# Second layer: moving the up-projection bias from a rank-2 matmul into the ScalarE residual copy, with the down-bias rows padded to 128 partitions

A Trainium2 kernel in raw Bass, reviewed for correctness before it was run.

## The reference

~~~python
import numpy as np
import jax
import jax.numpy as jnp
def _softmax(x, axis=-1):
    return jax.nn.softmax(x, axis=axis)
def _gelu(x):
    return jax.nn.gelu(x, approximate=True)
def _silu(x):
    return jax.nn.silu(x)
def _sigmoid(x):
    return jax.nn.sigmoid(x)
def _layernorm(x, axis=-1, eps=1e-05):
    m = jnp.mean(x, axis=axis, keepdims=True)
    v = jnp.var(x, axis=axis, keepdims=True)
    return (x - m) / jnp.sqrt(v + eps)
def _scatter_add(tgt, idx, src, axis=0):
    return tgt.at[idx].add(src)
def _segment_sum(src, seg, n):
    return jax.ops.segment_sum(src, seg, n)
kernel_name = 'mk_cond_seq_d2_seqx_r4_d7c5d6'
def setup_inputs(seed: int=0):
    np.random.seed(seed)
    _w = jnp.asarray
    def _rec_inputs():
        import jax
        import jax.numpy as jnp
        _rk = jax.random.key(seed)
        x = 0.5 + 0.2887 * jax.random.normal(jax.random.fold_in(_rk, 1), (64, 64, 512), jnp.float32)
        _lenS = 64 - jax.random.randint(jax.random.fold_in(_rk, 7), (64,), 0, max(1, 64 // 4) + 1, jnp.int32)
        _lenS2 = 64 - jax.random.randint(jax.random.fold_in(_rk, 8), (64,), 0, max(1, 64 // 4) + 1, jnp.int32)
        itok_B_17_1546 = jax.random.randint(jax.random.fold_in(_rk, 12), (64,), 17, 1547, jnp.int32)
        itok_B_1_2 = jax.random.randint(jax.random.fold_in(_rk, 13), (64,), 1, 3, jnp.int32)
        return (x, itok_B_17_1546, itok_B_1_2, _lenS)
    x, itok_B_17_1546, itok_B_1_2, _lenS = _rec_inputs()
    def _L0_cond_setup():
        import jax, jax.numpy as jnp
        import numpy as np
        B, T, V = (8, 128, 512)
        H = 4 * V
        key = jax.random.key(seed)
        ks = jax.random.split(key, 16)
        s = lambda n: 1.0 / np.sqrt(n)
        inp = {'x': jax.random.uniform(ks[0], (B, T, V), dtype=jnp.float32), 'lens': jax.random.randint(ks[1], (B,), 1, T, dtype=jnp.int64), 'target_codes': jax.random.randint(ks[2], (B,), 0, V, dtype=jnp.int64), 'Wq': jax.random.normal(ks[3], (V, V), jnp.float32) * s(V), 'Wk': jax.random.normal(ks[4], (V, V), jnp.float32) * s(V), 'Wv': jax.random.normal(ks[5], (V, V), jnp.float32) * s(V), 'Wp': jax.random.normal(ks[6], (V, V), jnp.float32) * s(V), 'bp': jnp.zeros((V,), jnp.float32), 'cW1': jax.random.normal(ks[7], (V, H), jnp.float32) * s(V), 'cb1': jnp.zeros((H,), jnp.float32), 'cW2': jax.random.normal(ks[8], (H, V), jnp.float32) * s(H), 'cb2': jnp.zeros((V,), jnp.float32), 'mW1': jax.random.normal(ks[9], (2 * V, H), jnp.float32) * s(2 * V), 'mb1': jnp.zeros((H,), jnp.float32), 'mW2': jax.random.normal(ks[10], (H, V), jnp.float32) * s(H), 'mb2': jnp.zeros((V,), jnp.float32)}
        return inp
    _L0_cond_all = _L0_cond_setup()
    _L0_cond_in = {k: v for k, v in _L0_cond_all.items() if k in ('Wq', 'Wk', 'Wv', 'Wp', 'bp', 'cW1', 'cb1', 'cW2', 'cb2', 'mW1', 'mb1', 'mW2', 'mb2')}
    del _L0_cond_all
    def _L1_cond_setup():
        import jax, jax.numpy as jnp
        import numpy as np
        H = 512
        K = 256
        R = 3
        B = 8
        S = 512
        LN_EPS = 1e-05
        key = jax.random.key(seed)
        ks = jax.random.split(key, 8)
        sd_d = 1.0 / np.sqrt(H)
        sd_u = 1.0 / np.sqrt(K)
        return {'role': jax.random.randint(ks[0], (B,), 0, R), 'hidden_states': jax.random.normal(ks[1], (B, S, H), dtype=jnp.float32), 'W_down': jax.random.uniform(ks[2], (R, H, K), jnp.float32, -sd_d, sd_d), 'b_down': jax.random.uniform(ks[3], (R, K), jnp.float32, -sd_d, sd_d), 'W_up': jax.random.uniform(ks[4], (R, K, H), jnp.float32, -sd_u, sd_u), 'b_up': jax.random.uniform(ks[5], (R, H), jnp.float32, -sd_u, sd_u), 'gamma': jnp.ones((R, H), jnp.float32), 'beta': jnp.zeros((R, H), jnp.float32)}
    _L1_cond_all = _L1_cond_setup()
    _L1_cond_in = {k: v for k, v in _L1_cond_all.items() if k in ('W_down', 'b_down', 'W_up', 'b_up', 'gamma', 'beta')}
    del _L1_cond_all
    return {'x': x, 'itok_B_17_1546': itok_B_17_1546, 'itok_B_1_2': itok_B_1_2, '_lenS': _lenS, 'L0_cond_Wq': _L0_cond_in['Wq'], 'L0_cond_Wk': _L0_cond_in['Wk'], 'L0_cond_Wv': _L0_cond_in['Wv'], 'L0_cond_Wp': _L0_cond_in['Wp'], 'L0_cond_bp': _L0_cond_in['bp'], 'L0_cond_cW1': _L0_cond_in['cW1'], 'L0_cond_cb1': _L0_cond_in['cb1'], 'L0_cond_cW2': _L0_cond_in['cW2'], 'L0_cond_cb2': _L0_cond_in['cb2'], 'L0_cond_mW1': _L0_cond_in['mW1'], 'L0_cond_mb1': _L0_cond_in['mb1'], 'L0_cond_mW2': _L0_cond_in['mW2'], 'L0_cond_mb2': _L0_cond_in['mb2'], 'L1_cond_W_down': _L1_cond_in['W_down'], 'L1_cond_b_down': _L1_cond_in['b_down'], 'L1_cond_W_up': _L1_cond_in['W_up'], 'L1_cond_b_up': _L1_cond_in['b_up'], 'L1_cond_gamma': _L1_cond_in['gamma'], 'L1_cond_beta': _L1_cond_in['beta']}
def reference(x, itok_B_17_1546, itok_B_1_2, _lenS, L0_cond_Wq, L0_cond_Wk, L0_cond_Wv, L0_cond_Wp, L0_cond_bp, L0_cond_cW1, L0_cond_cb1, L0_cond_cW2, L0_cond_cb2, L0_cond_mW1, L0_cond_mb1, L0_cond_mW2, L0_cond_mb2, L1_cond_W_down, L1_cond_b_down, L1_cond_W_up, L1_cond_b_up, L1_cond_gamma, L1_cond_beta):
    import jax
    import jax.numpy as jnp
    def _L0_cond_ref(x, lens, target_codes, Wq, Wk, Wv, Wp, bp, cW1, cb1, cW2, cb2, mW1, mb1, mW2, mb2):
        import jax, jax.numpy as jnp
        import numpy as np
        B, T, V = (8, 128, 512)
        H = 4 * V
        scale = V ** (-0.5)
        q = x @ Wq
        k = x @ Wk
        v = x @ Wv
        attn = jnp.einsum('btd,bTd->btT', q, k) * scale
        attn = jax.nn.softmax(attn, axis=-1)
        attn_out = jnp.einsum('btT,bTd->btd', attn, v) @ Wp + bp
        target_embed = jax.nn.one_hot(target_codes, V, dtype=x.dtype)[:, None, :]
        cms_out = jax.nn.gelu(attn_out @ cW1 + cb1, approximate=False) @ cW2 + cb2
        cms_out = cms_out + target_embed
        concat = jnp.concatenate([attn_out, cms_out], axis=-1)
        modifier = jax.nn.gelu(concat @ mW1 + mb1, approximate=False) @ mW2 + mb2
        out = jnp.clip(x + cms_out + modifier, 0.0, 1.0)
        return out
    def _L1_cond_ref(role, hidden_states, W_down, b_down, W_up, b_up, gamma, beta):
        import jax, jax.numpy as jnp
        import numpy as np
        H = 512
        K = 256
        R = 3
        B = 8
        S = 512
        LN_EPS = 1e-05
        h = jnp.einsum('bsh,bhk->bsk', hidden_states, W_down[role]) + b_down[role][:, None, :]
        h = jax.nn.gelu(h, approximate=False)
        u = jnp.einsum('bsk,bkh->bsh', h, W_up[role]) + b_up[role][:, None, :]
        y = hidden_states + u
        mean = jnp.mean(y, axis=-1, keepdims=True)
        var = jnp.mean(jnp.square(y - mean), axis=-1, keepdims=True)
        yn = (y - mean) * jax.lax.rsqrt(var + LN_EPS)
        return yn * gamma[role][:, None, :] + beta[role][:, None, :]
    x = _L0_cond_ref(x, _lenS, itok_B_17_1546, L0_cond_Wq, L0_cond_Wk, L0_cond_Wv, L0_cond_Wp, L0_cond_bp, L0_cond_cW1, L0_cond_cb1, L0_cond_cW2, L0_cond_cb2, L0_cond_mW1, L0_cond_mb1, L0_cond_mW2, L0_cond_mb2)
    x = _L1_cond_ref(itok_B_1_2, x, L1_cond_W_down, L1_cond_b_down, L1_cond_W_up, L1_cond_b_up, L1_cond_gamma, L1_cond_beta)
    return x
_drawn_inputs = setup_inputs
def setup_inputs(seed=0):
    import zlib
    import numpy as np
    out = dict(_drawn_inputs(seed))
    spreads = {'L0_cond_bp': (0.0, 0.1),
     'L0_cond_cb1': (0.0, 0.1),
     'L0_cond_cb2': (0.0, 0.1),
     'L0_cond_mb1': (0.0, 0.1),
     'L0_cond_mb2': (0.0, 0.1),
     'L1_cond_gamma': (1.0, 0.2),
     'L1_cond_beta': (0.0, 0.1)}
    factors = {'L0_cond_Wq': 5.584, 'L0_cond_Wk': 5.547, 'L1_cond_b_down': 2.712}
    for name, (base, spread) in spreads.items():
        noise = np.random.default_rng([zlib.crc32(name.encode()), seed]).standard_normal(out[name].shape)
        drawn = base * np.exp(spread * noise) if base else spread * noise
        out[name] = jnp.asarray(drawn.astype(out[name].dtype))
    for name, factor in factors.items():
        out[name] = (out[name] * factor).astype(out[name].dtype)
    return out
~~~

## The kernel before

This version passed the check below.

Parts that the change does not touch are left out, as marked.

~~~python
from contextlib import ExitStack
import concourse.bass as bass
from concourse import mybir
P = 128
F32 = mybir.dt.float32
F32R = mybir.dt.float32r
I32 = mybir.dt.int32
ALU = mybir.AluOpType
ACT = mybir.ActivationFunctionType
AX_X = mybir.AxisListType.X
B, S, D = 64, 64, 512
H = 4 * D
R, KD = 3, 256
TOK = 512
NT = B * S // TOK
BT = TOK // S
DC = D // P
JH = H // P
NP = TOK // P
SCALE = float(D) ** -0.5
LN_EPS = 1e-5
W1_STAGE, W1_RING, W2_RING = 4, 8, 2
W1_AHEAD = 4
QT, QA, QC, QM = DC, DC, JH, 2 * JH
Q_PRE = QT + QA + QC
Q_ITER = QT + QM + QA + QC
G_PRE = DC + DC + JH
G_ITER = DC + JH + DC + JH
LATE = B - BT
NG = 2 * R
NPAIR = B // 2 + 2 * (R // 2)
NSLOT = 2 * NPAIR
UNROLL = 4
LOOPS = (NPAIR - 3) // UNROLL
CB1, MB1, BP, CB2, MB2 = 0, JH, 2 * JH, 2 * JH + DC, 2 * JH + 2 * DC
NBIAS = 2 * JH + 3 * DC
def program(nc, xT, xk, w1c, w1m, w2c, w2m, wqT, wkT, wvT, wp, bias, target, role,
            wd, wu, bd, bu, gamma, beta, out):
    wa_dram = nc.dram_tensor("wa_blocks", (2 * DC, P, D), F32).ap()
    z_dram = nc.dram_tensor("z_by_batch", (B, P, DC * S), F32).ap()
    ctx = ExitStack()
    with ctx:
        def sb(name, shape, dt=F32, on=ctx):
            return on.enter_context(nc.sbuf_tensor(name, shape, dt))
        def sem(name):
            return ctx.enter_context(nc.semaphore(name))
        def f32(ap):
            return ap.bitcast(F32)
        def hl(name, shape, on=ctx):
            return sb(name + "_hi", shape, F32R, on), sb(name + "_lo", shape, F32R, on)
        bias_sb = sb("bias_sb", [P, NBIAS])
        ident = sb("ident", [P, P])
        iota_p = sb("iota_p", [P, DC])
        iota_f = sb("iota_f", [P, NSLOT])
        ohb = sb("ohb", [P, DC, B])
        first_t = sb("first_t", [1, NPAIR], I32)
        second_t = sb("second_t", [1, NPAIR], I32)
        role_t = sb("role_t", [1, NPAIR], I32)
        brow = sb("brow", [2, R, KD + D], F32R)
        mhalf = sb("mhalf", [P, 1])
        ones2f = sb("ones2f", [2, P])
        ones2 = sb("ones2", [2, P], F32R)
        early = ExitStack()
        x_st = sb("x_st", [P, DC, TOK], on=early)
        x_hl = sb("x_hi_lo", [P, 2, DC, TOK], F32R, early)
        x_hi, x_lo = x_hl[:, 0], x_hl[:, 1]
        xk_st = sb("xk_st", [P, 2, D], on=early)
        xk_hi, xk_lo = hl("xk", [P, D], early)
        t_hi, t_lo = hl("t", [P, DC, TOK], early)
        y_hi, y_lo = hl("y", [P, DC, TOK], early)
        with ExitStack() as tile0:
            role_i = sb("role_i", [B, 1], I32, tile0)
            role_f = sb("role_f", [B, 1], on=tile0)
            batch_f = sb("batch_f", [B, 3], on=tile0)
            group_f = sb("group_f", [B, 1], on=tile0)
            onehot = sb("onehot", [B, NG], on=tile0)
            before = sb("before", [B, B], on=tile0)
            ones = sb("ones", [B, B], on=tile0)
            even = sb("even", [B, B // 2], on=tile0)
            flags = sb("flags", [B, B // 2], on=tile0)
            half = sb("half", [B, NG], on=tile0)
            start = sb("start", [B, NG], on=tile0)
            rank_r = sb("rank_r", [B, NG], on=tile0)
            rank = sb("rank", [B, 1], on=tile0)
            slot1 = sb("slot1", [B, NSLOT], on=tile0)
            slots = sb("slots", [1, 3, NPAIR, 2], on=tile0)
            empty = sb("empty", [1, NPAIR, 2], on=tile0)
            fill = sb("fill", [1, 3, NPAIR], on=tile0)
            pick = sb("pick", [1, 3, NPAIR], on=tile0)
            rows_f = sb("rows_f", [R, KD + D], on=tile0)
            rows_hi, rows_lo = hl("rows", [R, KD + D], tile0)
            wv_st = sb("wv_st", [P, DC, D], on=tile0)
        main = ExitStack()
        cf = sb("cf", [P, DC, TOK], on=main)
        zt = sb("zt", [P, 2, TOK], on=main)
        h_hi, h_lo = hl("h", [P, 2, TOK], main)
        w2_hi, w2_lo = hl("w2", [P, W2_RING, D], main)
        w2_st = sb("w2_st", [P, W2_RING, D], on=main)
        w1_st = sb("w1_st", [P, W1_STAGE, D], on=main)
        w1_hi, w1_lo = hl("w1", [P, W1_RING, D], main)
        a_hi, a_lo = hl("a", [P, DC, TOK], main)
        c_hi, c_lo = hl("c", [P, DC, TOK], main)
        xr = sb("xr", [P, DC, TOK], on=main)
        zb = sb("zb", [P, BT, DC, S], on=main)
        hf = sb("hf", [P, 2, TOK], on=main)
        mx = sb("mx", [P, 1], on=main)
# ... lines 107 to 137 left out
        def bank(name):
            return ctx.enter_context(nc.psum_tensor(name, [P, 512], F32))
# ... lines 140 to 165 left out
        s_mm, s_sum, mx_s, nmx_s, exp_s = sem("scores_mm"), sem("scores_summed"), sem("row_max"), sem("neg_max"), sem("exp_done")
        rinv_s, pn_s = sem("row_inverse"), sem("p_normalised")
        pt_mm, pt_hi_s, pt_lo_s = sem("pt_mm"), sem("pt_hi_ready"), sem("pt_lo_ready")
        y_mm, y_sum, y_hi_s, y_lo_s = sem("y_mm"), sem("y_summed"), sem("y_hi_ready"), sem("y_lo_ready")
        cf_s, c_hi_s, c_lo_s = sem("cms_f32"), sem("cms_hi_ready"), sem("cms_lo_ready")
        xr_loaded, xr_sum = sem("xr_loaded"), sem("xr_summed")
        zt_s, z_ready, z_stored = sem("z_unclipped"), sem("z_ready"), sem("z_stored")
        const_in, const_s, pool_c = sem("constants_loaded"), sem("dve_constants"), sem("pool_constants")
        ohb_s, zero_p = sem("onehot_bias"), sem("p_exp_zeroed")
        qk_loaded = [sem(f"wq_wk_loaded{k}") for k in range(DC)]
        wv_loaded, wp_loaded = sem("wv_loaded"), sem("wp_loaded")
        qw_hi, qw_lo = sem("projection_hi"), sem("projection_lo")
        wa_mm, wa_out, wa_stored = sem("product_mm"), sem("product_out"), sem("product_stored")
        sort_in, sort_v, sort_mm, sorted_s = sem("roles_loaded"), sem("sort_vector"), sem("sort_mm"), sem("order_ready")
        l1_loaded, l1_hi, l1_lo = [sem("down_loaded"), sem("up_loaded")], sem("adapter_hi"), sem("adapter_lo")
        rows_loaded = sem("bias_rows_loaded")
        row_hi, row_lo, row_in = sem("bias_row_hi"), sem("bias_row_lo"), sem("bias_row_moved")
        gb_loaded, ones_s, mhalf_s = sem("gamma_beta_loaded"), sem("ones_ready"), sem("minus_half")
        zl = [sem(f"z_loaded{k}") for k in range(4)]
        zh_s, zl_s = sem("z_hi_split"), sem("z_lo_split")
        d_mm, gelu_s, ht_mm, ht_hi_s, ht_lo_s = sem("down_mm"), sem("gelu_done"), sem("ht_mm"), sem("ht_hi_ready"), sem("ht_lo_ready")
        u_mm, st_s, mv_s, ve_s = sem("up_mm"), sem("stats"), sem("mean_var"), sem("var_eps")
        rstd_s, yg_s, yo_s = sem("rstd"), sem("times_gamma"), sem("row_ready")
        a_stored = [sem(f"first_stored{k}") for k in range(UNROLL)]
        b_stored = [sem(f"second_stored{k}") for k in range(UNROLL)]
        zb_rows = zb[:].rearrange("p b c s -> p (b c s)").rearrange("p (k n) -> p k n", k=DC)
        def bcol(col):
            return bias_sb[:, col:col + 1]
        block = ctx.enter_context(nc.Block())
        @block.sync
        def _(sp):
            for k in range(DC):
                sp.dma_start(xr[:, k, :], wqT[:, k, :]).then_inc(qk_loaded[k], 16)
                sp.dma_start(zb_rows[:, k, :], wkT[:, k, :]).then_inc(qk_loaded[k], 16)
            sp.dma_start(x_st[:], xT[0]).then_inc(x0_loaded, 16)
            sp.dma_start(wv_st[:], wvT).then_inc(wv_loaded, 16)
            sp.dma_start(role_i[:], role).then_inc(sort_in, 16)
            sp.dma_start(bias_sb[:], bias).then_inc(const_in, 16)
            sp.dma_start(tgt_i[:], target.to_broadcast([P, B])).then_inc(const_in, 16)
            sp.wait_ge(qw_lo, 2 * DC)
            sp.dma_start(zb_rows, wp).then_inc(wp_loaded, 16)
            sp.wait_ge(row_lo, 1)
            for r in range(R):
                sp.dma_start(f32(brow[0:1, r, :]), f32(rows_hi[r:r + 1, :])).then_inc(row_in, 16)
                sp.dma_start(f32(brow[1:2, r, :]), f32(rows_lo[r:r + 1, :])).then_inc(row_in, 16)
            for k in range(2):
                sp.wait_ge(wa_out, DC * (k + 1))
                sp.dma_start(wa_dram[k * DC:(k + 1) * DC].rearrange("j p n -> p j n"), w1_st[:]).then_inc(wa_stored, 16)
            sp.wait_ge(wa_stored, 32)
            def load_w1(q, k, src, reuse=True):
                if reuse:
                    sp.wait_ge(w1_lo_s, q - (W1_STAGE - 1))
                sp.dma_start(w1_st[:, k % W1_STAGE, :], src).then_inc(w1_loaded[k % W1_STAGE], 16)
            def load_w2(n, k, src, reuse=True):
                if reuse:
                    sp.wait_ge(w2_lo_s, n - (W2_RING - 1))
                sp.dma_start(w2_st[:, k % W2_RING, :], src).then_inc(w2_loaded[k % W2_RING], 16)
            def head(q, n_end, src, w2_last, w2_next):
                for c in range(W1_AHEAD):
                    load_w1(q + c, c, src[c])
# ... lines 226 to 258 left out
            n_end = n + JH
            def load_z(n, slot):
                for k, table in enumerate((first_t, second_t)):
                    b = sp.value_load(table[0:1, bass.ds(n, 1)], min_val=0, max_val=B - 1)
                    sp.dma_start(zs[:, slot, k, :, :].rearrange("p c s -> p (c s)"),
                                 z_dram[bass.ds(b, 1)].rearrange("o p f -> (o p) f")).then_inc(zl[slot], 16)
            def store_second(n, u):
                b = sp.value_load(second_t[0:1, bass.ds(n, 1)], min_val=0, max_val=B - 1)
                dst = out[bass.ds(b, 1)].rearrange("o s d -> (o s) d")
                sp.wait_ge(a_stored[u % UNROLL], (n - u % UNROLL) * (16 // UNROLL) + 16)
                sp.dma_start(dst, yo[S:2 * S, u % UNROLL, :]).then_inc(b_stored[u % UNROLL], 16)
            sp.wait_ge(sorted_s, 3)
            sp.wait_ge(z_stored, (NT - 1) * 16)
            sp.wait_ge(xr_sum, NT * DC)
# ... lines 273 to 279 left out
            for n in range(2):
                sp.wait_ge(zl_s, n + 1)
                load_z(n + 4, n)
            def unit(m, u, load):
                if load:
                    sp.wait_ge(zl_s, m + 3)
                    load_z(m + 6, (u + 2) % 4)
                if not isinstance(m, int) or m:
                    store_second(m - 1, u + UNROLL - 1)
            sp.wait_ge(z_stored, NT * 16)
            unit(0, 0, True)
            sp_loops = (NPAIR - 7) // UNROLL
            with sp.Fori(0, sp_loops) as k:
                for u in range(UNROLL):
                    unit(k * UNROLL + (u + 1), u + 1, True)
            for m in range(sp_loops * UNROLL + 1, NPAIR):
                unit(m, m, m + 6 < NPAIR)
            store_second(NPAIR - 1, NPAIR - 1)
            for u in range(UNROLL):
                sp.wait_ge(b_stored[u], 16 * ((NPAIR - 1 - u) // UNROLL + 1))
        @block.gpsimd
        def _(pool):
            pool.dma_start(rows_f[:, 0:KD], bd).then_inc(rows_loaded, 16)
            pool.dma_start(rows_f[:, KD:KD + D], bu).then_inc(rows_loaded, 16)
            nc.gpsimd.memset(ident[:], 0.0).then_inc(pool_c, 1)
            nc.gpsimd.memset(before[:], 1.0).then_inc(pool_c, 1)
            nc.gpsimd.memset(mhalf[:], -0.5).then_inc(mhalf_s, 1)
            pool.wait_ge(pool_c, 2)
            pool.wait_ge(mhalf_s, 1)
            nc.gpsimd.affine_select(out=ident[:], in_=ident[:], compare_op=ALU.not_equal, fill=1.0,
                                    base=0, pattern=[[-1, P]], channel_multiplier=1).then_inc(pool_c, 1)
            nc.gpsimd.affine_select(out=before[:], in_=before[:], compare_op=ALU.is_gt, fill=0.0,
                                    base=0, pattern=[[1, B]], channel_multiplier=-1).then_inc(pool_c, 1)
            nc.gpsimd.iota(iota_p[:], pattern=[[P, DC]], base=0, channel_multiplier=1,
                           allow_small_or_imprecise_dtypes=True).then_inc(pool_c, 1)
            nc.gpsimd.iota(iota_f[:], pattern=[[1, NSLOT]], base=0, channel_multiplier=0,
                           allow_small_or_imprecise_dtypes=True).then_inc(pool_c, 1)
            nc.gpsimd.iota(even[:], pattern=[[2, B // 2]], base=0, channel_multiplier=0,
                           allow_small_or_imprecise_dtypes=True).then_inc(pool_c, 1)
# ... lines 319 to 328 left out
            with pool.Fori(0, NT - 1) as i:
# ... lines 330 to 333 left out
                nxt = (i + 2) % NT
                pool.dma_start(x_st[:], xT[bass.ds(nxt, 1)].rearrange("o p c n -> (o p) c n")).then_inc(x_loaded, 16)
                pool.wait_ge(z_ready, i * DC + DC)
                pool.dma_start(z_dram[bass.ds(i * BT, BT)].rearrange("b p f -> p b f"),
                               zb[:].rearrange("p b c s -> p b (c s)")).then_inc(z_stored, 16)
                pool.wait_ge(z_stored, i * 16 + 16)
                pool.dma_start(xr[:], xT[bass.ds(i + 1, 1)].rearrange("o p c n -> (o p) c n")).then_inc(xr_loaded, 16)
            pool.wait_ge(x_lo_s, (NT + 1) * DC)
            pool.dma_start(l1_st[:], wd.rearrange("p r k n -> p r (k n)")).then_inc(l1_loaded[0], 16)
# ... lines 343 to 345 left out
            pool.dma_start(z_dram[(NT - 1) * BT:NT * BT].rearrange("b p f -> p b f"),
                           zb[:].rearrange("p b c s -> p b (c s)")).then_inc(z_stored, 16)
            def inverse_std(n, slot):
                pool.wait_ge(ve_s, n + 1)
                nc.gpsimd.tensor_tensor(rstd[:, slot:slot + 1], veps[:, slot:slot + 1], mhalf[:],
# ... lines 351 to 369 left out
        def _(act):
            for k in range(DC):
                act.wait_ge(qk_loaded[k], 32)
                nc.scalar.copy(t_hi[:, k, :], xr[:, k, :]).then_inc(qw_hi, 1)
                nc.scalar.copy(y_hi[:, k, :], zb_rows[:, k, :]).then_inc(qw_hi, 1)
            def product(m):
                act.wait_ge(wa_mm, m + 1)
# ... lines 377 to 382 left out
            def split_w1(q, k):
                if isinstance(q, int) and q < 2 * DC:
                    act.wait_ge(wa_out, DC if q < DC else 2 * DC)
                else:
                    act.wait_ge(w1_loaded[k % W1_STAGE], (q - 2 * DC - k % W1_STAGE) * (16 // W1_STAGE) + 16)
                nc.scalar.copy(w1_hi[:, k % W1_RING, :], w1_st[:, k % W1_STAGE, :]).then_inc(w1_hi_s, 1)
            def split_w2(n, k):
                act.wait_ge(w2_loaded[k % W2_RING], (n - k % W2_RING) * (16 // W2_RING) + 16)
                act.wait_ge(acc_mm, n - 1)
                nc.scalar.copy(w2_hi[:, k % W2_RING, :], w2_st[:, k % W2_RING, :]).then_inc(w2_hi_s, 1)
            def split_x(t, c):
                if isinstance(t, int) and t == 0:
                    act.wait_ge(x0_loaded, 16)
                else:
                    act.wait_ge(x_loaded, t * 16)
                nc.scalar.copy(x_hi[:, c, :], x_st[:, c, :]).then_inc(x_hi_s, 1)
            def softmax(m):
                act.wait_ge(nmx_s, m + 1)
                for k in range(2):
                    r = slice(k * S, (k + 1) * S)
                    ins = nc.scalar.activation(pe_[r, r], s_sb[r, :], ACT.Exp, bias=nmx[r, :], scale=SCALE,
                                               accum_out=rs[r, :])
                ins.then_inc(exp_s, 1)
            def split_xk(m, p):
                act.wait_ge(xk_loaded[p % 2], (m - p % 2) * 8 + 16)
                nc.scalar.copy(xk_hi[:], xk_st[:, p % 2, :]).then_inc(xk_hi_s, 1)
            def split_pt(m, bank):
                act.wait_ge(pt_mm, m + 1)
                nc.scalar.copy(pt_hl[:, 0], pt_part(bank)).then_inc(pt_hi_s, 1)
            def split_y(m, p, h):
                act.wait_ge(y_sum, m * 2 + h + 1)
                nc.scalar.copy(y_hi[:, 2 * h:2 * h + 2, p * P:(p + 1) * P], y_sb[:, 2 * h:2 * h + 2]).then_inc(y_hi_s, 1)
            def attention(m, s):
                p = s // 4
# ... lines 417 to 424 left out
            def stage_a(g, q, pos):
                for c in range(DC):
                    act.wait_ge(h_mm, g + c + 1)
                    nc.scalar.activation(a_hi[:, c, :], hb[c % 2][:], ACT.Identity,
                                         bias=bcol(BP + c)).then_inc(h_hi_s, 1)
                    split_w1(q + c + W1_AHEAD, pos + c + W1_AHEAD)
            def gelu(g, j, col):
# ... lines 432 to 434 left out
                nc.scalar.activation(hf[:, j % 2, :], hb[j % 2][:], ACT.Gelu,
                                     bias=bcol(col + j)).then_inc(h_hi_s, 1)
            def stage_c(g, q, pos, n, x_next):
                for j in range(JH):
# ... lines 439 to 441 left out
                    if 4 <= j < 4 + DC:
                        split_x(x_next, j - 4)
            def stage_m(g, q, pos, n, pair, last=False):
                for j in range(JH):
                    for k in (2 * j, 2 * j + 1):
# ... lines 447 to 450 left out
                        split_w2(n + j + 1, j + 1)
                    if pair is not None:
                        attention(pair, j)
                    if last:
                        split_l1(j)
                        if j >= JH - 2:
                            split_z(j - (JH - 2), j - (JH - 2))
            def split_l1(j):
                for load, w, j0 in ((0, wd_hi, 4), (1, wu_hi, 10)):
                    if j0 <= j < j0 + R:
                        act.wait_ge(l1_loaded[load], 16)
                        nc.scalar.copy(w[:, j - j0].rearrange("p k n -> p (k n)"), l1_st[:, j - j0, :]).then_inc(l1_hi, 1)
            def split_z(n, u):
                if isinstance(n, int) and n < 2:
                    act.wait_ge(l1_lo, 2 * R)
                slot = u % 4
                act.wait_ge(zl[slot], (n - slot) * 8 + 32)
                src = zs[:, slot].rearrange("p k c s -> p c k s")
                nc.scalar.copy(z_hi[:, u % 2].rearrange("p c (k s) -> p c k s", k=2), src)
                nc.scalar.copy(zf[:, slot].rearrange("p c (k s) -> p c k s", k=2), src).then_inc(zh_s, 1)
            def cms_hi(t):
                for c in range(DC):
                    act.wait_ge(cf_s, t * DC + c + 1)
                    nc.scalar.copy(c_hi[:, c, :], cf[:, c, :]).then_inc(c_hi_s, 1)
            for c in range(DC):
                split_x(0, c)
            for m in (1, 3):
                product(m)
            for k in range(DC):
                split_w1(k, k)
            act.wait_ge(wv_loaded, 16)
            for c in range(DC):
                act.wait_ge(h_mm, c + 1)
                nc.scalar.copy(t_hi[:, c, :], hb[c % 2][:]).then_inc(h_hi_s, 1)
                if c == 0:
                    act.wait_ge(wp_loaded, 16)
                nc.scalar.copy(a_hi[:, c, :], wv_st[:, c, :]).then_inc(qw_hi, 1)
                nc.scalar.copy(c_hi[:, c, :], zb_rows[:, c, :]).then_inc(qw_hi, 1)
            act.wait_ge(zero_p, 1)
            softmax(0)
# ... lines 491 to 507 left out
            act.wait_ge(w2_loaded[0], 16)
            nc.scalar.copy(w2_hi[:, 0, :], w2_st[:, 0, :]).then_inc(w2_hi_s, 1)
            for j in range(JH):
                split_w1(QT + QA + j + W1_AHEAD, j + W1_AHEAD)
                gelu(2 * DC, j, CB1)
                if j == 0:
                    act.wait_ge(w2_loaded[1], 16)
                    nc.scalar.copy(w2_hi[:, 1, :], w2_st[:, 1, :]).then_inc(w2_hi_s, 1)
                else:
                    split_w2(j + 1, j + 1)
                if 4 <= j < 4 + DC:
                    split_x(1, j - 4)
            with act.Fori(0, NT - 1) as i:
# ... lines 521 to 523 left out
                for c in range(DC):
                    for e in ((), (0, 1), (2,), (3,))[c]:
                        act.wait_ge(cf_s, i * DC + e + 1)
                        nc.scalar.copy(c_hi[:, e, :], cf[:, e, :]).then_inc(c_hi_s, 1)
                    act.wait_ge(h_mm, g + c + 1)
                    nc.scalar.copy(t_hi[:, c, :], hb[c % 2][:]).then_inc(h_hi_s, 1)
                    split_w1(q + c + W1_AHEAD, c + W1_AHEAD)
                stage_m(g + DC, q + QT, QT, n, i * NP + NP)
# ... lines 532 to 535 left out
            stage_m(g, q, 0, n, None, last=True)
            def gelu_pair(n, slot):
                act.wait_ge(d_mm, n + 1)
                nc.scalar.activation(hs[:, slot, :], d_ps[slot][:, 0:KD], ACT.Gelu).then_inc(gelu_s, 1)
            def unit(n, u, z, d):
                act.wait_ge(ht_mm, n + 1)
                nc.scalar.copy(ht_hi[:, u % 2, :], ht_ps[u % 2][:, 0:KD]).then_inc(ht_hi_s, 1)
                if z:
                    split_z(n + 2, u + 2)
# ... lines 545 to 555 left out
        def _(dve):
            nc.vector.memset(pe_[:], 0.0).then_inc(zero_p, 1)
            nc.vector.memset(ones[:], 1.0).then_inc(const_s, 1)
            dve.wait_ge(pool_c, 7)
            def split_projection(n, lo, hi, src):
                dve.wait_ge(qw_hi, n + 1)
                nc.vector.tensor_tensor(lo, src, f32(hi), ALU.subtract).then_inc(qw_lo, 1)
            nc.vector.memset(ones2f[:], 1.0).then_inc(ones_s, 1)
            dve.wait_ge(ones_s, 1)
            nc.vector.tensor_copy(ones2[:], ones2f[:]).then_inc(ones_s, 1)
            for k in range(DC):
                split_projection(2 * k, t_lo[:, k, :], t_hi[:, k, :], xr[:, k, :])
# ... lines 568 to 647 left out
            def split_xk(m, p):
                dve.wait_ge(xk_hi_s, m + 1)
                nc.vector.tensor_tensor(xk_lo[:], xk_st[:, p % 2, :], f32(xk_hi[:]),
                                        ALU.subtract).then_inc(xk_lo_s, 1)
            def split_pt(m, bank):
                dve.wait_ge(pt_hi_s, m + 1)
                nc.vector.tensor_tensor(pt_hl[:, 1], pt_part(bank), f32(pt_hl[:, 0]), ALU.subtract).then_inc(pt_lo_s, 1)
            def sum_y(m, h, bank):
                dve.wait_ge(y_mm, m * 2 + h + 1)
                nc.vector.reduce_sum(y_sb[:, 2 * h:2 * h + 2], y_parts(bank).rearrange("p c h n -> p c n h"),
                                     AX_X).then_inc(y_sum, 1)
            def split_y(m, p, h):
                dve.wait_ge(y_hi_s, m * 2 + h + 1)
                half = (slice(None), slice(2 * h, 2 * h + 2), slice(p * P, (p + 1) * P))
                nc.vector.tensor_tensor(y_lo[half], y_sb[:, 2 * h:2 * h + 2], f32(y_hi[half]),
                                        ALU.subtract).then_inc(y_lo_s, 1)
            def attention(m, s):
                p = s // 4
# ... lines 666 to 675 left out
            def t_lo_half(g, c):
                dve.wait_ge(h_hi_s, g + c + 1)
                nc.vector.tensor_tensor(t_lo[:, c, :], hb[c % 2][:], f32(t_hi[:, c, :]),
                                        ALU.subtract).then_inc(h_lo_s, 1)
            def stage_a(g, q, pos, between=None):
                for c in range(DC):
                    dve.wait_ge(h_hi_s, g + c + 1)
                    nc.vector.scalar_tensor_tensor(out=a_lo[:, c, :], in0=hb[c % 2][:], scalar=bcol(BP + c),
                                                   in1=f32(a_hi[:, c, :]), op0=ALU.add,
                                                   op1=ALU.subtract).then_inc(h_lo_s, 1)
                    split_w1(q + c + W1_AHEAD, pos + c + W1_AHEAD)
                    if between:
                        between(c)
            def h_lo_half(g, j):
                dve.wait_ge(h_hi_s, g + j + 1)
                nc.vector.tensor_tensor(h_lo[:, j % 2, :], hf[:, j % 2, :], f32(h_hi[:, j % 2, :]),
                                        ALU.subtract).then_inc(h_lo_s, 1)
            def stage_c(g, q, pos, n, x_next, more={}, t=None):
                for j in range(JH):
# ... lines 695 to 704 left out
                    if j in more:
                        more[j]()
            def stage_m(g, q, pos, n, t, pair, last=False):
                for j in range(JH):
                    for k in (2 * j, 2 * j + 1):
# ... lines 710 to 719 left out
                        attention(pair, j)
                    if last:
                        split_l1(j)
                        if j >= JH - 2:
                            split_z(j - (JH - 2), j - (JH - 2))
            def split_l1(j):
                for w_hi, w_lo, j0, at in ((wd_hi, wd_lo, 4, 0), (wu_hi, wu_lo, 10, R)):
                    if j0 <= j < j0 + R:
                        r = j - j0
                        dve.wait_ge(l1_hi, at + r + 1)
                        nc.vector.tensor_tensor(w_lo[:, r].rearrange("p k n -> p (k n)"), l1_st[:, r, :],
                                                f32(w_hi[:, r]).rearrange("p k n -> p (k n)"),
                                                ALU.subtract).then_inc(l1_lo, 1)
            def split_z(n, u):
                dve.wait_ge(zh_s, n + 1)
                nc.vector.tensor_tensor(z_lo[:, u % 2], zf[:, u % 4], f32(z_hi[:, u % 2]), ALU.subtract).then_inc(zl_s, 1)
            def batches(ap):
                return ap.rearrange("p (b s) -> p b s", s=S)
            def cms_f32(t, c, n_end):
                if c == 0:
                    dve.wait_ge(acc_mm, n_end)
                oh = ohb[:, c, bass.ds(t * BT, BT)]
                nc.vector.tensor_tensor(batches(cf[:, c, :]), batches(acc[c][:]),
                                        oh.unsqueeze(2).to_broadcast([P, BT, S]),
                                        ALU.add).then_inc(cf_s, 1)
            def add_x(t, c):
                dve.wait_ge(cf_s, t * DC + c + 1)
                dve.wait_ge(xr_loaded, t * 16 + 16)
                nc.vector.tensor_tensor(xr[:, c, :], xr[:, c, :], cf[:, c, :], ALU.add).then_inc(xr_sum, 1)
            def cms_lo(t, c):
                dve.wait_ge(c_hi_s, t * DC + c + 1)
                nc.vector.tensor_tensor(c_lo[:, c, :], cf[:, c, :], f32(c_hi[:, c, :]),
                                        ALU.subtract).then_inc(c_lo_s, 1)
            def z_sum(t, c, n_end):
                if c == 0:
                    dve.wait_ge(acc_mm, n_end)
                    dve.wait_ge(xr_sum, t * DC + DC)
                if c >= 2:
                    dve.wait_ge(z_ready, t * DC + c - 1)
                nc.vector.scalar_tensor_tensor(out=zt[:, c % 2, :], in0=acc[c][:], scalar=bcol(MB2 + c),
                                               in1=xr[:, c, :], op0=ALU.add, op1=ALU.add).then_inc(zt_s, 1)
            def z_clip(t, c):
                dve.wait_ge(zt_s, t * DC + c + 1)
                nc.vector.tensor_scalar(zb[:, :, c, :], batches(zt[:, c % 2, :]), 0.0, 1.0,
                                        ALU.max, ALU.min).then_inc(z_ready, 1)
            def z_chunk(t, c, n_end):
                z_sum(t, c, n_end)
                z_clip(t, c)
            for c in range(DC):
                split_x(0, c)
            dve.wait_ge(rows_loaded, 32)
            nc.vector.tensor_copy(rows_hi[:], rows_f[:]).then_inc(row_hi, 1)
            dve.wait_ge(row_hi, 1)
            nc.vector.tensor_tensor(rows_lo[:], rows_f[:], f32(rows_hi[:]), ALU.subtract).then_inc(row_lo, 1)
            for m in (0, 2):
                product(m)
            for k in range(DC):
                split_w1(k, k)
            for c in range(DC):
                t_lo_half(0, c)
                split_projection(2 * DC + 2 * c, a_lo[:, c, :], a_hi[:, c, :], wv_st[:, c, :])
                split_projection(2 * DC + 2 * c + 1, c_lo[:, c, :], c_hi[:, c, :], zb_rows[:, c, :])
            row_max(0, s_banks0[0])
            normalise_p(0)
            for p in range(NP):
                split_pt(p, s_banks0[p % 2])
# ... lines 786 to 844 left out
            def stats(n, u):
                dve.wait_ge(u_mm, n + 1)
                nc.vector.bn_stats(st6[:], u_ps[u % 4][:]).then_inc(st_s, 1)
            def moments(n, slot):
                nc.vector.bn_aggr(mv[:, slot], st6[:]).then_inc(mv_s, 1)
                dve.wait_ge(mv_s, n + 1)
                nc.vector.tensor_scalar(veps[:, slot:slot + 1], mv[:, slot, 1:2], LN_EPS, None, ALU.add).then_inc(ve_s, 1)
            def of_role(table, r):
                return table[:, bass.ds(r, 1), :].rearrange("p o d -> p (o d)")
            def centre(n, u, r):
                nc.vector.scalar_tensor_tensor(out=yg[:, u % 2, :], in0=u_ps[u % 4][:], scalar=mv[:, u % 2, 0:1],
                                               in1=of_role(gam, r), op0=ALU.subtract, op1=ALU.mult).then_inc(yg_s, 1)
            def scale_shift(n, u, r, reuse):
                if reuse:
# ... lines 859 to 900 left out
        def _(pe):
# ... lines 902 to 907 left out
            ALL = slice(0, TOK)
# ... lines 909 to 978 left out
            def values(m, h, bank):
# ... lines 980 to 987 left out
                for c in range(2):
                    cols = slice((2 * h + c) * P, (2 * h + c + 1) * P)
                    nc.tensor.matmul(wide[:, c], xk_hi[:, cols], pt_hl[:], start=True, stop=False)
                    ins = nc.tensor.matmul(wide[:, c, 1], xk_lo[:, cols], pt_hl[:, 0], start=False, stop=True)
                ins.then_inc(y_mm, 1)
            def attention(m, s, before_second_layer):
                p = s // 4
# ... lines 995 to 1004 left out
            def stage_c(g, free, more={}):
                for j in range(JH):
# ... lines 1007 to 1009 left out
                    if j in more:
                        more[j]()
            def stage_m(g, pos, t, pair, flush=None):
                pe.wait_ge(h_lo_s, g - 1)
                half_step(pos, 0, 0, (a_hi, a_lo), True, False)
# ... lines 1015 to 1072 left out
                stage_c(ga + DC, (zt_s, i * DC + DC))
            g = (NT - 1) * G_ITER + G_PRE
            stage_m(g, 0, NT - 1, None, flush=lambda: second_layer(g, JH - 1))
            second_layer(g + JH, JH - 1)
            pe.wait_ge(l1_lo, 2 * R)
            pe.wait_ge(ones_s, 2)
            pe.wait_ge(row_in, 2 * R * 16)
            def pair_role(n):
                return pe.value_load(role_t[0:1, bass.ds(n, 1)], min_val=0, max_val=R - 1)
            def rows(ap, r):
                return ap[:, bass.ds(r, 1)].rearrange("p o n -> p (o n)")
            def down(n, u):
                r = pair_role(n)
                pe.wait_ge(zl_s, n + 1)
                ps = d_ps[u % 2][:, 0:KD]
                nc.tensor.matmul(ps, ones2[:], rows(brow[:, :, 0:KD], r), start=True, stop=False)
                for k in range(DC):
                    w = [rows(half[:, :, k, :], r) for half in (wd_hi, wd_lo)]
                    ins = mm3(ps, (z_hi[:, u % 2, k, :], z_lo[:, u % 2, k, :]), w, False, k == DC - 1)
                ins.then_inc(d_mm, 1)
            def turn(n, u):
                r = pair_role(n)
                pe.wait_ge(gelu_s, n + 1)
                for k in range(KD // P):
                    ins = nc.tensor.transpose(ht_ps[u % 2][:, k * P:(k + 1) * P], hs[:, u % 2, k * P:(k + 1) * P],
                                              ident[:])
                ins.then_inc(ht_mm, 1)
                ps = u_ps[u % 4]
                if isinstance(n, int) and n < 4:
                    pe.wait_ge(zt_s, (NT - 1) * DC + n + 1)
                else:
                    pe.wait_ge(yg_s, n - 3)
                nc.tensor.matmul(ps[:], ones2[:], rows(brow[:, :, KD:KD + D], r), start=True, stop=False)
                for k in range(DC):
                    nc.tensor.matmul(ps[:, k * P:(k + 1) * P], zf[:, u % 4, k, :], ident[:], start=False,
                                     stop=False, is_transpose=True)
                return r
            def up(n, u, r):
                pe.wait_ge(ht_lo_s, n + 1)
                for k in range(KD // P):
                    w = [rows(half[:, :, k, :], r) for half in (wu_hi, wu_lo)]
                    cols = slice(k * P, (k + 1) * P)
                    ins = mm3(u_ps[u % 4][:], (ht_hi[:, u % 2, cols], ht_lo[:, u % 2, cols]), w, False,
                              k == KD // P - 1)
                ins.then_inc(u_mm, 1)
            def unit(n, u, d):
                r = turn(n, u)
                if d:
                    down(n + 1, u + 1)
                up(n, u, r)
# ... lines 1123 to 1131 left out
def kernel(**inputs):
# ... lines 1133 to 1135 left out
    a = {k.removeprefix("L0_cond_").removeprefix("L1_cond_"): np.asarray(v) for k, v in inputs.items()}
    def rows(w):
        return w.reshape(-1, P, w.shape[-1]).transpose(1, 0, 2)
    def blocks(w):
# ... lines 1140 to 1165 left out
    args = [nc.dram_tensor(n, v.shape, mybir.dt.from_np(v.dtype), kind="ExternalInput").ap() for n, v in arrays.items()]
    out = nc.dram_tensor("out", (B, S, D), F32, kind="ExternalOutput").ap()
# ... lines 1168 to 1171 left out
~~~

## The change

The up bias no longer enters `u_ps` through a matmul of `ones2` with `brow`. ScalarE adds it while it makes the residual copy `zf`, as a per-partition bias column picked by the pair's role from a new table `bucol`, and the first PE transpose of `zf` opens the accumulation group. VectorE forms `z_lo` straight from `zs`, so the down projection need not wait for `zf`, and PE waits for `zf` through a new semaphore. The remaining down-bias rows become a full 128-row operand, zero below row 1.

~~~diff
--- before.py
+++ after.py
@@ -55,12 +55,13 @@
         ohb = sb("ohb", [P, DC, B])
         first_t = sb("first_t", [1, NPAIR], I32)
         second_t = sb("second_t", [1, NPAIR], I32)
         role_t = sb("role_t", [1, NPAIR], I32)
-        brow = sb("brow", [2, R, KD + D], F32R)
+        brow = sb("brow", [P, R, KD], F32R)
+        bucol = sb("bucol", [P, R, DC])
         mhalf = sb("mhalf", [P, 1])
-        ones2f = sb("ones2f", [2, P])
-        ones2 = sb("ones2", [2, P], F32R)
+        ones2f = sb("ones2f", [P, P])
+        ones2 = sb("ones2", [P, P], F32R)
         early = ExitStack()
         x_st = sb("x_st", [P, DC, TOK], on=early)
         x_hl = sb("x_hi_lo", [P, 2, DC, TOK], F32R, early)
         x_hi, x_lo = x_hl[:, 0], x_hl[:, 1]
@@ -86,10 +87,10 @@
             slots = sb("slots", [1, 3, NPAIR, 2], on=tile0)
             empty = sb("empty", [1, NPAIR, 2], on=tile0)
             fill = sb("fill", [1, 3, NPAIR], on=tile0)
             pick = sb("pick", [1, 3, NPAIR], on=tile0)
-            rows_f = sb("rows_f", [R, KD + D], on=tile0)
-            rows_hi, rows_lo = hl("rows", [R, KD + D], tile0)
+            rows_f = sb("rows_f", [R, KD], on=tile0)
+            rows_hi, rows_lo = hl("rows", [R, KD], tile0)
             wv_st = sb("wv_st", [P, DC, D], on=tile0)
         main = ExitStack()
         cf = sb("cf", [P, DC, TOK], on=main)
         zt = sb("zt", [P, 2, TOK], on=main)
@@ -177,13 +178,13 @@
         qw_hi, qw_lo = sem("projection_hi"), sem("projection_lo")
         wa_mm, wa_out, wa_stored = sem("product_mm"), sem("product_out"), sem("product_stored")
         sort_in, sort_v, sort_mm, sorted_s = sem("roles_loaded"), sem("sort_vector"), sem("sort_mm"), sem("order_ready")
         l1_loaded, l1_hi, l1_lo = [sem("down_loaded"), sem("up_loaded")], sem("adapter_hi"), sem("adapter_lo")
-        rows_loaded = sem("bias_rows_loaded")
+        rows_loaded, brow_zero, bu_loaded = sem("bias_rows_loaded"), sem("bias_rows_zeroed"), sem("up_bias_loaded")
         row_hi, row_lo, row_in = sem("bias_row_hi"), sem("bias_row_lo"), sem("bias_row_moved")
         gb_loaded, ones_s, mhalf_s = sem("gamma_beta_loaded"), sem("ones_ready"), sem("minus_half")
         zl = [sem(f"z_loaded{k}") for k in range(4)]
-        zh_s, zl_s = sem("z_hi_split"), sem("z_lo_split")
+        zh_s, zl_s, zf_s = sem("z_hi_split"), sem("z_lo_split"), sem("z_plus_bias")
         d_mm, gelu_s, ht_mm, ht_hi_s, ht_lo_s = sem("down_mm"), sem("gelu_done"), sem("ht_mm"), sem("ht_hi_ready"), sem("ht_lo_ready")
         u_mm, st_s, mv_s, ve_s = sem("up_mm"), sem("stats"), sem("mean_var"), sem("var_eps")
         rstd_s, yg_s, yo_s = sem("rstd"), sem("times_gamma"), sem("row_ready")
         a_stored = [sem(f"first_stored{k}") for k in range(UNROLL)]
@@ -200,12 +201,16 @@
             sp.dma_start(x_st[:], xT[0]).then_inc(x0_loaded, 16)
             sp.dma_start(wv_st[:], wvT).then_inc(wv_loaded, 16)
             sp.dma_start(role_i[:], role).then_inc(sort_in, 16)
             sp.dma_start(bias_sb[:], bias).then_inc(const_in, 16)
+            with nc.allow_non_contiguous_dma("a table of 12 columns, once"):
+                for r in range(R):
+                    sp.dma_start(bucol[:, r, :], bu[0, r].rearrange("(c p) -> p c", p=P)).then_inc(bu_loaded, 16)
             sp.dma_start(tgt_i[:], target.to_broadcast([P, B])).then_inc(const_in, 16)
             sp.wait_ge(qw_lo, 2 * DC)
             sp.dma_start(zb_rows, wp).then_inc(wp_loaded, 16)
             sp.wait_ge(row_lo, 1)
+            sp.wait_ge(brow_zero, 1)
             for r in range(R):
                 sp.dma_start(f32(brow[0:1, r, :]), f32(rows_hi[r:r + 1, :])).then_inc(row_in, 16)
                 sp.dma_start(f32(brow[1:2, r, :]), f32(rows_lo[r:r + 1, :])).then_inc(row_in, 16)
             for k in range(2):
@@ -299,9 +304,9 @@
                 sp.wait_ge(b_stored[u], 16 * ((NPAIR - 1 - u) // UNROLL + 1))
         @block.gpsimd
         def _(pool):
             pool.dma_start(rows_f[:, 0:KD], bd).then_inc(rows_loaded, 16)
-            pool.dma_start(rows_f[:, KD:KD + D], bu).then_inc(rows_loaded, 16)
+            nc.gpsimd.memset(f32(brow[:]), 0.0).then_inc(brow_zero, 1)
             nc.gpsimd.memset(ident[:], 0.0).then_inc(pool_c, 1)
             nc.gpsimd.memset(before[:], 1.0).then_inc(pool_c, 1)
             nc.gpsimd.memset(mhalf[:], -0.5).then_inc(mhalf_s, 1)
             pool.wait_ge(pool_c, 2)
@@ -462,13 +467,19 @@
                         nc.scalar.copy(w[:, j - j0].rearrange("p k n -> p (k n)"), l1_st[:, j - j0, :]).then_inc(l1_hi, 1)
             def split_z(n, u):
                 if isinstance(n, int) and n < 2:
                     act.wait_ge(l1_lo, 2 * R)
+                    act.wait_ge(bu_loaded, 16 * R)
+                    act.wait_ge(sorted_s, 3)
                 slot = u % 4
                 act.wait_ge(zl[slot], (n - slot) * 8 + 32)
                 src = zs[:, slot].rearrange("p k c s -> p c k s")
-                nc.scalar.copy(z_hi[:, u % 2].rearrange("p c (k s) -> p c k s", k=2), src)
-                nc.scalar.copy(zf[:, slot].rearrange("p c (k s) -> p c k s", k=2), src).then_inc(zh_s, 1)
+                nc.scalar.copy(z_hi[:, u % 2].rearrange("p c (k s) -> p c k s", k=2), src).then_inc(zh_s, 1)
+                r = act.value_load(role_t[0:1, bass.ds(n, 1)], min_val=0, max_val=R - 1)
+                for c in range(DC):
+                    ins = nc.scalar.activation(zf[:, slot, c, :].rearrange("p (k s) -> p k s", k=2), src[:, c],
+                                               ACT.Identity, bias=bucol[:, bass.ds(r, 1), c])
+                ins.then_inc(zf_s, 1)
             def cms_hi(t):
                 for c in range(DC):
                     act.wait_ge(cf_s, t * DC + c + 1)
                     nc.scalar.copy(c_hi[:, c, :], cf[:, c, :]).then_inc(c_hi_s, 1)
@@ -731,9 +742,13 @@
                                                 f32(w_hi[:, r]).rearrange("p k n -> p (k n)"),
                                                 ALU.subtract).then_inc(l1_lo, 1)
             def split_z(n, u):
                 dve.wait_ge(zh_s, n + 1)
-                nc.vector.tensor_tensor(z_lo[:, u % 2], zf[:, u % 4], f32(z_hi[:, u % 2]), ALU.subtract).then_inc(zl_s, 1)
+                pair = (slice(None), u % 2)
+                nc.vector.tensor_tensor(z_lo[pair].rearrange("p c (k s) -> p c k s", k=2),
+                                        zs[:, u % 4].rearrange("p k c s -> p c k s"),
+                                        f32(z_hi[pair]).rearrange("p c (k s) -> p c k s", k=2),
+                                        ALU.subtract).then_inc(zl_s, 1)
             def batches(ap):
                 return ap.rearrange("p (b s) -> p b s", s=S)
             def cms_f32(t, c, n_end):
                 if c == 0:
@@ -766,9 +781,9 @@
                 z_sum(t, c, n_end)
                 z_clip(t, c)
             for c in range(DC):
                 split_x(0, c)
-            dve.wait_ge(rows_loaded, 32)
+            dve.wait_ge(rows_loaded, 16)
             nc.vector.tensor_copy(rows_hi[:], rows_f[:]).then_inc(row_hi, 1)
             dve.wait_ge(row_hi, 1)
             nc.vector.tensor_tensor(rows_lo[:], rows_f[:], f32(rows_hi[:]), ALU.subtract).then_inc(row_lo, 1)
             for m in (0, 2):
@@ -1084,9 +1099,9 @@
             def down(n, u):
                 r = pair_role(n)
                 pe.wait_ge(zl_s, n + 1)
                 ps = d_ps[u % 2][:, 0:KD]
-                nc.tensor.matmul(ps, ones2[:], rows(brow[:, :, 0:KD], r), start=True, stop=False)
+                nc.tensor.matmul(ps, ones2[:], rows(brow[:], r), start=True, stop=False)
                 for k in range(DC):
                     w = [rows(half[:, :, k, :], r) for half in (wd_hi, wd_lo)]
                     ins = mm3(ps, (z_hi[:, u % 2, k, :], z_lo[:, u % 2, k, :]), w, False, k == DC - 1)
                 ins.then_inc(d_mm, 1)
@@ -1101,11 +1116,11 @@
                 if isinstance(n, int) and n < 4:
                     pe.wait_ge(zt_s, (NT - 1) * DC + n + 1)
                 else:
                     pe.wait_ge(yg_s, n - 3)
-                nc.tensor.matmul(ps[:], ones2[:], rows(brow[:, :, KD:KD + D], r), start=True, stop=False)
+                pe.wait_ge(zf_s, n + 1)
                 for k in range(DC):
-                    nc.tensor.matmul(ps[:, k * P:(k + 1) * P], zf[:, u % 4, k, :], ident[:], start=False,
+                    nc.tensor.matmul(ps[:, k * P:(k + 1) * P], zf[:, u % 4, k, :], ident[:], start=k == 0,
                                      stop=False, is_transpose=True)
                 return r
             def up(n, u, r):
                 pe.wait_ge(ht_lo_s, n + 1)
~~~

## The check

The check is the build for the chip, then a run in the instruction-level simulator with its race detector on. The run must end, and the outputs must be finite and agree with the reference within bounds. The ways it can end:

A. it passes
B. a data race: two accesses to the same memory (SBUF, PSUM or DRAM) that nothing orders, a PSUM bank conflict among them
C. a semaphore race: a wait that different increments can meet, or an increment or clear that is not ordered with a wait and can change what the wait sees
D. deadlock or hang: instructions wait on each other for ever, whether the build finds the cycle, the simulator stops, or the run times out
E. NaN or inf turns up in an output or on the way
F. wrong values: finite, but they differ from the reference by more than the check allows
G. a read of memory that was never written or still holds another tile's data, or an access out of bounds
H. the build refuses the kernel: no space, an operand or instruction that the hardware rules do not allow, or a check of the builder such as low-precision accumulation
I. the chip stops the program with an error

## The review, before the run

**`zs`, the DMA landing buffer (least trust).** SP writes it in `load_z`, slot n % 4, through `zl[slot]`. SP reuses a slot after `sp.wait_ge(zl_s, n + 1)` then `load_z(n + 4, n)`, and in `unit` after `sp.wait_ge(zl_s, m + 3)` then `load_z(m + 6, (u + 2) % 4)`. The change touches neither wait.

Before, ScalarE made both copies out of `zs` and only the second carried `.then_inc(zh_s, 1)`. VectorE waited on `zh_s` and then raised `zl_s`. So `zl_s >= n + 1` covered every read of the slot.

Now `zh_s` rises on the `z_hi` copy alone. ScalarE then does a `value_load` and four `activation` calls that still read `src`, a view of `zs[:, slot]`. They signal only `zf_s`, and only PE waits on `zf_s`.

Trace n = 0:
- ScalarE copies `z_hi` and `zh_s` becomes 1.
- VectorE subtracts, reading `zs` slot 0, and `zl_s` becomes 1.
- SP passes `wait_ge(zl_s, 1)` and issues `load_z(4, 0)` into slot 0.
- Nothing on that chain includes the four activations of n = 0.

In steady state, `load_z(m + 6)` and the activations of pair m + 2 share slot (m + 2) % 4. SP's earlier `a_stored` waits concern pair m − 2 and do not cover them. By the ScalarE page's costs four short activations take over a microsecond, and one 512-element subtract takes less. DMA latency may keep the values right, but no semaphore orders this read before the write. A wait on `zf_s` in SP is missing.

**`zf`.** ScalarE writes it and PE reads it after `pe.wait_ge(zf_s, n + 1)`. ScalarE rewrites slot (n + 2) % 4 after `ht_mm >= n + 1`, which lies behind pair n − 2's transposes in PE order. VectorE no longer reads it. Safe.

**`z_hi`, `z_lo`.** Two slots, with the same guards as before. The new subtract has three free dims per operand (c, k, s), with matching shapes. Safe.

**`u_ps`.** The transpose with `start=k == 0` clears the bank's bits. The transposes for k = 1..3 overwrite their own columns, and `mm3` adds with no start. The PSUM page says fp32 transposes set the bits. The waits on `zt_s` and `yg_s` still precede the group. Safe.

**`brow`.** GpSimd zeroes it, SP waits `brow_zero` before the row DMAs, and PE waits `row_in` for 96 = 6 × 16. Rows 2 to 127 are zero, so the all-ones 128-row operand gives hi + lo. Safe.

**`bucol`, `role_t`.** Three DMAs add 48 to `bu_loaded`, and ScalarE waits `16 * R` = 48. It also waits `sorted_s` 3 before its `value_load`. `rows_loaded` falls to 16 for one DMA. Safe.

**Semaphores and liveness.** `zh_s`, `zl_s` and `zf_s` each rise once per pair, with one producer each. ScalarE makes `zf` for pair n two units ahead, so PE's new wait closes no cycle.

**SBUF overlay.** The `rows` tensors shrink by about 6 KB, so `wv_st` moves down onto parts of `cf`, `zt` and `h_hi`. VectorE's reads of `wv_st`, and ScalarE's through `qw_hi`, precede those writes. `rows_hi` and `rows_lo` lie over `cf`. Space falls overall.

**Build risks.** `bu[0, r]` needs a leading unit dimension on `bu`, and the wrapper is not shown. The old DMA paired `bu` with an [R, D] slice. The activation bias has a register offset, and an fp32 memset feeds an F32R operand. Each might be refused.

**Numerics.** z + b_up is rounded once in fp32 before the transpose, which is harmless under a LayerNorm.

Chances: A 8%, B 69%, C 1%, D 2%, E 1%, F 3%, G 2%, H 13%, I 1%.

Forecast: B.

## The result

The version failed with a data race.

~~~text
RaceCondition: Single-core race (core 0)
WRITE(zs) without proper synchronization with prior op READ(zs) which is Activation instruction #1568, but this WRITE is only synchronized with Activation instructions through #1567. The current op is SDMA packets on HWDGE queue of SP (qSPDynamicHW) engines 0,1,2,3,4,5,6,7,8,9,10,11,12,13,14,15 (#731 on engine 0).
Prior Instruction I-2816 : ACT Activation out=[dt.float32@zf_set:[[2048, 128], [1, 128]]] in=[dt.float32@zs_set:[[2048, 128], [256, 2], [1, 64]], dt.float32@bucol_set:R[Activation_tmp_2814][[12, 128], [4, 1]], 1, 0] func=ActivationFunctionType.Identity 
Current Instruction I-738 :  SP DMACopy out=[dt.float32@zs_set:[[2048, 128], [1, 256]], R64[SP_bcreg0_lo:SP_bcreg0_hi]] in=[dt.float32@z_by_batch_set:R[SP_tmp_736][[256, 128], [1, 256]], R64[SP_bcreg0_lo:SP_bcreg0_hi]] queue=qSPDynamicHW mode=Copy oob_is_err=True cce_op=AluOpType.bypass single_packet=False ant_dge_precooked=True  update:S[z_loaded0]+=16
~~~

## The repair

A later version passed the same check. Against the failing version:

~~~diff
--- before.py
+++ after.py
@@ -278,22 +278,24 @@
             sp.wait_ge(c_lo_s, NT * DC)
             for n in range(4):
                 load_z(n, n)
             sp.wait_ge(w1_lo_s, q + QM)
             sp.wait_ge(w2_lo_s, n_end)
             sp.dma_start(gam[:], gamma.to_broadcast([P, R, D])).then_inc(gb_loaded, 16)
             sp.dma_start(bet[:], beta.to_broadcast([P, R, D])).then_inc(gb_loaded, 16)
             for n in range(2):
                 sp.wait_ge(zl_s, n + 1)
+                sp.wait_ge(zf_s, n + 1)
                 load_z(n + 4, n)
             def unit(m, u, load):
                 if load:
                     sp.wait_ge(zl_s, m + 3)
+                    sp.wait_ge(zf_s, m + 3)
                     load_z(m + 6, (u + 2) % 4)
                 if not isinstance(m, int) or m:
                     store_second(m - 1, u + UNROLL - 1)
             sp.wait_ge(z_stored, NT * 16)
             unit(0, 0, True)
             sp_loops = (NPAIR - 7) // UNROLL
             with sp.Fori(0, sp_loops) as k:
                 for u in range(UNROLL):
                     unit(k * UNROLL + (u + 1), u + 1, True)
~~~

## Which parts matter

Each of these was run through the same check:

- only the part of the repair at lines 287 to 287 (from `load_z(n + 4, n)`) of the failing version: failed with a data race, as before
- only the part of the repair at lines 291 to 291 (from `load_z(m + 6, (u + 2) % 4)`) of the failing version: failed with a data race, as before

## Why

**The fault.** Each `zs` slot is filled by SP's `load_z` and refilled for a later pair. The guards on refilling are `sp.wait_ge(zl_s, n + 1)` before `load_z(n + 4, n)`, and `sp.wait_ge(zl_s, m + 3)` before `load_z(m + 6, (u + 2) % 4)`. The change left both as they were but altered what `zl_s` proves.

Before, ScalarE read the slot twice, for `z_hi` and then for `zf`, and only the second copy carried `.then_inc(zh_s, 1)`. VectorE waited on `zh_s`, subtracted and raised `zl_s`. So `zl_s` at n + 1 meant that both ScalarE reads were over.

After the change, `zh_s` rises on the `z_hi` copy. Four `activation` calls then read `src`, still a view of `zs[:, slot]`, and only the last of them signals, through `zf_s`. The only wait on `zf_s` is PE's, before the transposes. The chain that SP relies on is now `z_hi` copy, `zh_s`, VectorE's subtract, `zl_s`, DMA. The four later reads are not on it.

**The message.** The prior instruction reads `zs`, takes a bias from `bucol` and writes `zf`, so it is one of the four activations. Its printed patterns carry no static offset on `zs` or `zf`, which fits slot 0 and c = 0. The current instruction is an SP copy from `z_by_batch` into `zs` that updates `z_loaded0`, the semaphore of slot 0.

The write is "only synchronized with Activation instructions through #1567", while the read is #1568. That gap of one fits #1567 being the `z_hi` copy, which carries `zh_s`, and #1568 being the first activation after it. In code order the first refill of slot 0 is `load_z(4, 0)`, after `wait_ge(zl_s, 1)`. The message does not name the trip.

**The repair.** It adds `sp.wait_ge(zf_s, n + 1)` and `sp.wait_ge(zf_s, m + 3)` beside the old waits. `zf_s` rises once per pair, on the fourth activation, and ScalarE's queue is strict FIFO. At n + 1 all four reads of pair n are therefore done, and at m + 3 those of pair m + 2, whose slot is (m + 2) % 4, the one being refilled. This orders the accesses themselves and does not merely quiet the check. The `zl_s` waits are still needed, because VectorE's subtract now reads `zs` directly.

Both lines are needed, as the runs of parts show. With only the first, the refills in `unit` stay exposed. With only the second, `load_z(4, 0)` and `load_z(5, 1)` do. Each alone failed with a data race.

The new waits close no cycle: ScalarE's `split_z` does not wait for the refill of the slot it is reading, and the repaired version ran to its end.

The rest of the change has nothing to do with the fault and stays unchanged in the repaired version. That covers the padded `brow` and `ones2`, `bucol` and its loads, `start=k == 0` on the transposes, PE's wait on `zf_s` and the shorter `rows` tensors.

Putting `zh_s` back on the last activation in place of `zf_s`, with PE waiting on `zh_s` instead, would also restore the order, at the cost of making `z_lo` and the down projection wait for `zf` (not run).

**Not settled.** Which refill the message caught, and whether any value came out wrong before the detector stopped the run.

## On a chip

It could do harm: no semaphore keeps the refill behind the activations, so `zf` could take columns of a later pair and the residual would be silently wrong. By the ScalarE, VectorE and DMA pages, four 128-column activations with a pointer bias take about 1.27 µs, against about 0.69 µs for the 512-element fp32 subtract plus about 0.6 µs to the DMA's first byte, so the margin is near zero before semaphore and register-load costs. This rests on those pages and the code; nothing shown ran on a chip.

## The review in hindsight

The review was right, in both letter and cause. The deciding step was to ask what `zl_s` had covered before and what it covers now: "Now `zh_s` rises on the `z_hi` copy alone", followed by the four activations that "still read `src`, a view of `zs[:, slot]`" and "signal only `zf_s`, and only PE waits on `zf_s`".

It then walked n = 0 through to `load_z(4, 0)`, and checked the steady state with m + 6 against m + 2. There it also ruled out the `a_stored` waits as cover, since they concern pair m − 2. It named the repair, a wait on `zf_s` in SP, and the two places it described are the two that the runs of parts show to be needed.

The build risks it listed, the leading dimension of `bu`, the register-held bias offset and the memset into an F32R tensor, did not come true: the build went through. No real flaw in the argument.

## What to carry to other kernels

When a semaphore increment moves from the last of several reads to an earlier one, list every wait that depends on it, through other engines too, and ask which reads it no longer covers. A buffer's refill must wait for all its readers; here that took two semaphores, `zl_s` for VectorE and `zf_s` for ScalarE. Look for every place that refills the buffer, the prologue as well as the steady loop: mending either one alone still raced.
